# A change to a kernel

A Trainium2 kernel in raw Bass for eight cores. Each change is traced through the code before it is run; then its result is given, and at the end why.

## The inputs

The reference program's inputs, by name, type and shape, before any split over the cores:

~~~text
L0_attn_hidden_states: float32 [4, 2048, 2048]
L0_attn_w_q: float32 [128, 2048]
L0_attn_w_k: float32 [128, 2048]
L0_attn_w_v: float32 [128, 2048]
L0_attn_w_o: float32 [2048, 128]
L0_attn_gate: float32 [1]
L0_attn_M: float32 [128, 128]
L0_attn_z: float32 [128]
L0_ffn_w_gate: float32 [8192, 2048]
L0_ffn_w_up: float32 [8192, 2048]
L0_ffn_w_down: float32 [2048, 8192]
~~~

## The kernel

This version passes the check below. Parts that the changes do not touch are left out, as marked.

~~~python
import numpy as np
import concourse.bass as bass
import concourse.mybir as mybir
from concourse.bass_utils import run_bass_kernel_spmd
from contextlib import ExitStack
F32 = mybir.dt.float32
BF16 = mybir.dt.bfloat16
F16 = mybir.dt.float16
F8 = mybir.dt.float8e4
U16 = mybir.dt.uint16
Alu = mybir.AluOpType
Act = mybir.ActivationFunctionType
Axis = mybir.AxisListType
B, S, H, D, I = 4, 2048, 2048, 128, 8192
T = 1024
HT = T // 2
NC = H // 128
NG = I // 2048
EPS_ATT = 1e-6
EPS_LN = 1e-5
W_UNIT = 2.0 ** -14
A_UNIT = 2.0 ** -6
W_MAX = 6.0 * W_UNIT
A_MAX = 7.5 * A_UNIT
ROUND_512 = 1.5 * 2.0 ** 32
STICKY = 2.0 ** 110
TINY = 2.0 ** -100
SILU_SCALE = 2.0 ** 16
Y_SCALE = 2.0 ** 32
EXP_BITS = 0x7F80
ALL_BITS = 0x7FFF
KV_ORDER = (0, 1, 4, 5, 2, 3, 6, 7)
def units():
    order = [("gu", 0, t) for t in range(NC)]
    for g in range(NG):
        if g + 1 < NG:
            order += [("gu", g + 1, t) for t in range(NC)]
        order += [("dn", g, j) for j in range(NC // 2)]
    return order
UNITS = units()
NU = len(UNITS)
def gu_index(v):
    if 0 <= v < NU and UNITS[v][0] == "gu":
        return UNITS[v][1] * NC + UNITS[v][2]
    return None
def dn_index(v):
    if 0 <= v < NU and UNITS[v][0] == "dn":
        return (UNITS[v][1] * (NC // 2) + UNITS[v][2]) * 4
    return None
def gu_unit(n):
    return [v for v in range(NU) if gu_index(v) == n][0]
def dn_unit(e):
    return [v for v in range(NU) if dn_index(v) == e - e % 4][0]
LAST = (NG - 1) * NC * 2
DN_ALL = NG * NC * 2
def part_buffer(e):
    return (e // 2) % 2
def part_uses(e, b):
    return sum(1 for k in range(0, e - e % 2, 2) if part_buffer(k) == b)
def slots_to_quantize(u):
    if not 0 <= u < NU:
        return []
    kind, g, t = UNITS[u]
    if kind == "gu" and g > 0:
        return [(g - 1) * NC + t]
    if kind == "dn" and g == NG - 2:
        return [(NG - 1) * NC + 2 * t, (NG - 1) * NC + 2 * t + 1]
    return []
def build_program():
    nc = bass.Bass("TRN2", target_bir_lowering=False)
    xown = nc.dram_tensor("xown", [NC, 128, T], F32, kind="ExternalInput").ap()
    xprev = nc.dram_tensor("xprev", [NC, 128, T], F32, kind="ExternalInput").ap()
    wqA = nc.dram_tensor("wqA", [128, H], F32, kind="ExternalInput").ap()
    wkA = nc.dram_tensor("wkA", [128, H], F32, kind="ExternalInput").ap()
    wvA = nc.dram_tensor("wvA", [128, H], F32, kind="ExternalInput").ap()
    woA = nc.dram_tensor("woA", [128, H], F32, kind="ExternalInput").ap()
    Mm = nc.dram_tensor("Mm", [D, D], F32, kind="ExternalInput").ap()
    zv = nc.dram_tensor("zv", [D, 1], F32, kind="ExternalInput").ap()
    gate = nc.dram_tensor("gate", [128, 1], F32, kind="ExternalInput").ap()
    cflag = nc.dram_tensor("cflag", [128, 1], F32, kind="ExternalInput").ap()
    umask = nc.dram_tensor("umask", [128, 128], F32, kind="ExternalInput").ap()
    identf = nc.dram_tensor("identf", [128, 128], F32, kind="ExternalInput").ap()
    swapf = nc.dram_tensor("swapf", [128, 128], F32, kind="ExternalInput").ap()
    onesh = nc.dram_tensor("onesh", [128, 128], F32, kind="ExternalInput").ap()
    wgA = nc.dram_tensor("wgA", [NG, NC, 128, H], F32, kind="ExternalInput").ap()
    wuA = nc.dram_tensor("wuA", [NG, NC, 128, H], F32, kind="ExternalInput").ap()
    wdA = nc.dram_tensor("wdA", [NG, NC, 128, H], F32, kind="ExternalInput").ap()
    yout = nc.dram_tensor("y", [8, 128, H], F32, kind="ExternalOutput").ap()
    resd = nc.dram_tensor("resd", [NC // 2, 128, 8, 2, 128], F32, kind="Internal").ap()
    with ExitStack() as st:
        sem = lambda n: st.enter_context(nc.semaphore(n))
        sb = lambda n, shp, dt=F32: st.enter_context(nc.sbuf_tensor(n, shp, dt))
        XQ = sb("XQ", [128, NC * T], BF16)
        INTER = sb("INTER", [128, NC * T])
        IQ = sb("IQ", [128, NC * T], BF16)
        WST = [sb("WST0", [128, 4096]), sb("WST1", [128, 4096])]
        ABS = sb("ABS", [128, 4096], BF16)
        Y16 = sb("Y16", [128, 4096], F16)
        WQ = [sb("WQ0", [128, 4096], BF16), sb("WQ1", [128, 4096], BF16)]
        YB = sb("YB", [128, 2 * HT])
        IM = sb("IM", [128, 4 * T], BF16)
        IABS, IRUN, IEM, IINV = (IM[:, i * T:(i + 1) * T] for i in range(4))
        Q8 = sb("Q8", [128, T], F8)
        AM = [sb("AM0", [128, 256], BF16), sb("AM1", [128, 256], BF16)]
        AMX = sb("AMX", [128, 256], BF16)
        WEM = sb("WEM", [128, 256], BF16)
        WINV = sb("WINV", [128, 256], BF16)
        swapb = sb("swapb", [128, 128], BF16)
        bank = [st.enter_context(nc.psum_tensor(f"bank{i}", [128, 512], F32)) for i in range(8)]
        psP, psI = bank[6], bank[7]
        kvbank = lambda k: bank[k % 4][:, (k // 4) * 256:(k // 4 + 1) * 256]
        rbank = (bank[3], bank[4], bank[5], bank[7])
        turn_bank = lambda n: (bank[0], bank[3], bank[4], bank[5])[n % 4] if n < NC + 8 else psI
        islot = lambda t: INTER[:, t * T:(t + 1) * T]
        ihalf = lambda t, hf: INTER[:, t * T + hf * HT:t * T + (hf + 1) * HT]
        ps = lambda p: bank[p % 6]
        psG = lambda n, hf: ps(4 * gu_unit(n) + 2 * hf)
        psU = lambda n, hf: ps(4 * gu_unit(n) + 2 * hf + 1)
        psD = lambda e: ps(4 * dn_unit(e) + e % 4)
        hi_of = lambda ap: ap.bitcast(BF16).rearrange("p (n two) -> p n two", two=2)[:, :, 1]
        lo16 = lambda ap: ap.bitcast(U16).rearrange("p (n two) -> p n two", two=2)[:, :, 0]
        lobf = lambda ap: ap.bitcast(BF16).rearrange("p (n two) -> p n two", two=2)[:, :, 0]
        wtile = lambda v, i: WST[v % 2][:, i * 2048:(i + 1) * 2048]
        pair3 = lambda ap: ap.rearrange("p (i c m) -> p i c m", i=2, m=128)
        part = [YB[:], IM[:, 0:2 * T].bitcast(F32)]
        ypair = lambda e: part[part_buffer(e)]
        ypart = lambda e: ypair(e)[:, (e % 2) * HT:(e % 2 + 1) * HT]
        words = lambda a, n: IQ[:, 2 * a:2 * (a + n)].bitcast(F32)
        halfs = lambda a, n: IQ[:, 2 * a:2 * a + n]
        mwords = lambda a, n: IM[:, 2 * a:2 * (a + n)].bitcast(F32)
        mhalfs = lambda a, n: IM[:, 2 * a:2 * a + n]
        wat = [INTER[:, (8 + 2 * i) * T:(10 + 2 * i) * T] for i in range(4)]
        xbf = lambda c: XQ[:, c * T:(c + 1) * T]
        wkv, wqb, wob = IM, halfs(0, 2048), halfs(1024, 2048)
        sqT, skT = words(2048, 1024), words(3072, 1024)
        zeros = halfs(2048, 512)
        skm = [words(4096 + 128 * k, 128) for k in range(8)]
        v1m = [words(5120 + 130 * k, 129) for k in range(8)]
        mzs = [words(6160 + 258 * i, 258) for i in range(2)]
        psk = [words(6676 + 128 * i, 128) for i in range(2)]
        pv1 = [words(6932 + 130 * i, 129) for i in range(2)]
        xsum = words(6676, 1024)
        wsum, wmean = words(7700, 1), words(7701, 1)
        exq = [words(512 * i, 512) for i in range(2)]
        obf = halfs(0, 1024)
        msk = [mwords(128 * i, 128) for i in range(2)]
        mout = mwords(256, 128)
        obt = [mhalfs(384 + 64 * i, 128) for i in range(2)]
        den, rec, rgs = mwords(512, 2), mwords(514, 2), mwords(516, 2)
        mhi = [mhalfs(520 + 256 * i, 512) for i in range(2)]
        mlo = [mhalfs(1032 + 256 * i, 512) for i in range(2)]
        lsq = [words(a, 512) for a in (2048, 3072, 4096, 5120)]
        rstd = [words(2560, 512), words(4608, 512)]
        var = [words(3584, 512), words(5640, 512)]
        umask_s, onesh_s, swapf_s, ident_s = (YB[:, 128 * i:128 * (i + 1)] for i in range(4))
        gate_s, cflag_s, gs = YB[:, 512:513], YB[:, 513:514], YB[:, 514:516]
        identb = YB[:, 516:580].bitcast(BF16)
        negb = YB[:, 580:644].bitcast(BF16)
        pex = [YB[:, 644 + 128 * i:772 + 128 * i] for i in range(2)]
        turned = [words(a, 512) for a in (0, 512, 1024, 1536, 6656, 7168)]
        yt = INTER[:].rearrange("p (j k m) -> p j k m", k=8, m=256)
        sums = YB[:, 512:640]
        ysum = lambda k, s, j: sums[:, k * 16 + s * 8 + j:k * 16 + s * 8 + j + 1]
        junk = [YB[:, 256 * i:256 * (i + 1)] for i in range(2)]
        tot = [YB[:, 640 + 16 * b:644 + 16 * b] for b in range(4)]
        avg = [YB[:, 644 + 16 * b:648 + 16 * b] for b in range(4)]
        fvar = [YB[:, 648 + 16 * b:650 + 16 * b] for b in range(4)]
        fstd = [YB[:, 650 + 16 * b:652 + 16 * b] for b in range(4)]
        off = YB[:, 704:712]
        yres = [words(2048 * k, 2048) for k in range(4)] + [WST[k // 2][:, (k % 2) * 2048:(k % 2 + 1) * 2048] for k in range(4)]
        d_const = sem("d_const")
        d_turn = [sem(f"d_turn{i}") for i in range(6)]
        d_wat = [sem(f"d_wat{i}") for i in range(4)]
        d_x = [sem(f"d_x{c}") for c in range(NC)]
        d_w = [[sem(f"d_w{s}{i}") for i in range(2)] for s in range(2)]
        d_acc = [sem(f"d_acc{i}") for i in range(2)]
        d_rl = [sem(f"d_rl{j}") for j in range(NC // 2)]
        d_out = sem("d_out")
        wat_cast, w_sum, w_mean, cst_bf, neg_set, zero_set, gate_sig, gate_two = (
            sem("wat_cast"), sem("w_sum"), sem("w_mean"), sem("cst_bf"), sem("neg_set"), sem("zero_set"), sem("gate_sig"), sem("gate_two"))
        xp_cast, pkv_chunk, pk_exp, pk_min, pk_sig, pv_cp, s_mm, s_cp = (
            sem("xp_cast"), sem("pkv_chunk"), sem("pk_exp"), sem("pk_min"), sem("pk_sig"), sem("pv_cp"),
            sem("s_mm"), sem("s_cp"))
        v_ones, x_cast, x_add, x_mean, m_hi, m_lo, qk_mm, qk_exp, qk_min, qk_sig = (
            sem("v_ones"), sem("x_cast"), sem("x_add"), sem("x_mean"), sem("m_hi"), sem("m_lo"),
            sem("qk_mm"), sem("qk_exp"), sem("qk_min"), sem("qk_sig"))
        kv_mm, k_exp, k_min, k_sig, v_cp = sem("kv_mm"), sem("k_exp"), sem("k_min"), sem("k_sig"), sem("v_cp")
        a_mm, a_msk, st_mm, st_add, o_mm, o_den, o_rec, o_rg, o_mem, o_out, o_tr, o_cp = (
            sem("a_mm"), sem("a_msk"), sem("st_mm"), sem("st_add"), sem("o_mm"), sem("o_den"), sem("o_rec"),
            sem("o_rg"), sem("o_mem"), sem("o_out"), sem("o_tr"), sem("o_cp"))
        r_mm, r_ev, r_sq, ln_sum, ln_var, ln_rec, ln_std, ln_nrm = (
            sem("r_mm"), sem("r_ev"), sem("r_sq"), sem("ln_sum"), sem("ln_var"), sem("ln_rec"),
            sem("ln_std"), sem("ln_nrm"))
        x_abs, x_run, x_perm, x_max, x_em, x_inv, xq_y, xq_c, xq_o = (
            sem("x_abs"), sem("x_run"), sem("x_perm"), sem("x_max"), sem("x_em"), sem("x_inv"),
            sem("xq_y"), sem("xq_c"), sem("xq_o"))
        w_abs, w_stk, w_l1, w_l2, w_l3, w_am, w_perm, w_max, w_em, w_inv, w_y, w_mag, w_clip, w_q = (
            sem("w_abs"), sem("w_stk"), sem("w_l1"), sem("w_l2"), sem("w_l3"), sem("w_am"), sem("w_perm"),
            sem("w_max"), sem("w_em"), sem("w_inv"), sem("w_y"), sem("w_mag"), sem("w_clip"), sem("w_q"))
        gu_mm, i_silu, i_mul, i_abs, i_run, i_perm, i_max, i_em, i_inv = (
            sem("gu_mm"), sem("i_silu"), sem("i_mul"), sem("i_abs"), sem("i_run"), sem("i_perm"), sem("i_max"),
            sem("i_em"), sem("i_inv"))
        iq_y, iq_c, iq_o = sem("iq_y"), sem("iq_c"), sem("iq_o")
        dn_mm, dn_cp, dn_add = sem("dn_mm"), sem("dn_cp"), sem("dn_add")
        t_mm, t_cp = sem("t_mm"), sem("t_cp")
        y_sq, y_tot, y_avg, y_msq, y_var, y_rec, y_std, y_off, y_nrm_s, y_nrm_v = (
            sem("y_sq"), sem("y_tot"), sem("y_avg"), sem("y_msq"), sem("y_var"), sem("y_rec"), sem("y_std"),
            sem("y_off"), sem("y_nrm_s"), sem("y_nrm_v"))
        def multiplied(h, v):
            if gu_index(v) is not None:
                h.wait_ge(gu_mm, 2 * gu_index(v) + 2)
            else:
                h.wait_ge(dn_mm, dn_index(v) + 4)
        def down_read(h, n):
            h.wait_ge(dn_cp, min(n, LAST))
            if n > LAST:
                h.wait_ge(dn_add, 2 * (n - LAST))
        def bank_read(h, p):
            if p >= 0:
                if gu_index(p // 4) is not None:
                    h.wait_ge(i_mul, 2 * gu_index(p // 4) + (p % 4) // 2 + 1)
                else:
                    down_read(h, dn_index(p // 4) + p % 4 + 1)
        with nc.Block() as blk:
            @blk.sync
            def _(h):
                def load(v, i):
                    kind, g, t = UNITS[v]
                    if kind == "gu":
                        src = (wgA, wuA)[i][g, t]
                    else:
                        src = wdA[g, 2 * t + i]
                    if v >= 2:
                        h.wait_ge(w_y, 2 * (v - 2) + i + 1)
                    h.dma_start(out=wtile(v, i), in_=src).then_inc(d_w[v % 2][i], 16)
                def load_xp(c):
                    if c >= 8:
                        h.wait_ge(wat_cast, (c - 8) // 2 + 1)
                    h.dma_start(out=islot(c), in_=xprev[c]).then_inc(d_x[c], 16)
                h.dma_start(out=wat[0], in_=wkA).then_inc(d_wat[0], 16)
                h.dma_start(out=wat[1], in_=wvA).then_inc(d_wat[1], 16)
                load_xp(0)
                load_xp(1)
                h.dma_start(out=umask_s, in_=umask).then_inc(d_const, 16)
                h.dma_start(out=onesh_s, in_=onesh).then_inc(d_const, 16)
                h.dma_start(out=swapf_s, in_=swapf).then_inc(d_const, 16)
                h.dma_start(out=ident_s, in_=identf).then_inc(d_const, 16)
                h.dma_start(out=gate_s, in_=gate).then_inc(d_const, 16)
                h.dma_start(out=cflag_s, in_=cflag).then_inc(d_const, 16)
                for i in range(2):
                    h.dma_start(out=mzs[i][:, 0:128], in_=Mm).then_inc(d_const, 16)
                    h.dma_start(out=mzs[i][:, 128:129], in_=zv).then_inc(d_const, 16)
# ... lines 253 to 270 left out
                for n in range(2 * NC):
                    h.wait_ge(t_cp, n + 1)
                    c, hf = n % NC, n // NC
                    h.dma_start(out=resd[c // 2][:, 4 * hf:4 * hf + 4, c % 2, :],
                                in_=turned[n % 6].rearrange("p (k m) -> p k m", m=128)).then_inc(d_turn[n % 6], 16)
                for v in range(5, NU):
                    for i in range(2):
                        load(v, i)
                    if UNITS[v - 4][0] == "dn" and UNITS[v - 4][1] == NG - 2:
                        j = UNITS[v - 4][2]
                        e = (NG - 2) * NC * 2 + 4 * j
                        h.wait_ge(iq_y, (NG - 1) * NC + 2 * j + 2)
                        for k in (e, e + 2):
                            h.wait_ge(d_acc[part_buffer(k)], 16 * (part_uses(k, part_buffer(k)) + 1))
                        h.dma_start(out=yt[:, j], in_=resd[j].rearrange("p k i m -> p k (i m)")).then_inc(d_rl[j], 16)
                for n in range(16):
                    k, i = n // 2, n % 2
                    if k % 2 == 0:
                        h.wait_ge(y_nrm_s, k + i + 1)
                    else:
                        h.wait_ge(y_nrm_v, k + i)
                    h.dma_start(out=yout[k][:, i * T:(i + 1) * T], in_=yres[k][:, i * T:(i + 1) * T]).then_inc(d_out, 16)
                h.wait_ge(d_out, 16 * 16)
            @blk.tensor
            def _(h):
                def perm_weights(v):
                    h.wait_ge(w_am, v + 1)
                    if v >= 1:
                        h.wait_ge(w_max, v)
                    h.matmul(psP[:, (v % 2) * 256:(v % 2 + 1) * 256], swapb[:], AM[v % 2][:],
                             start=True, stop=True).then_inc(w_perm, 1)
                def perm_x(hf):
                    h.wait_ge(x_run, (hf + 1) * (NC - 1))
                    if hf > 0:
                        h.wait_ge(x_max, hf)
                    h.matmul(psI[:], swapb[:], IRUN[:, hf * HT:(hf + 1) * HT], start=True, stop=True).then_inc(x_perm, 1)
                def perm_inter(g, hf):
                    h.wait_ge(i_run, (g + 1) * (NC - 1))
                    if hf > 0 or g > 0:
                        h.wait_ge(i_max, 2 * g + hf)
                    h.matmul(psI[:], swapb[:], IRUN[:, hf * HT:(hf + 1) * HT], start=True, stop=True).then_inc(i_perm, 1)
                def turn(n):
                    c, hf = n % NC, n // NC
                    tb = turn_bank(n)
                    h.wait_ge(ln_nrm, n + 1)
                    if n >= NC + 8:
                        h.wait_ge(t_cp, n)
                    elif n >= 4:
                        h.wait_ge(t_cp, n - 3)
                    for q in range(4):
                        mm = h.transpose(tb[:, q * 128:(q + 1) * 128], ihalf(c, hf)[:, q * 128:(q + 1) * 128], ident_s)
                    mm.then_inc(t_mm, 1)
                def clear_kv():
                    for k in range(4):
                        h.matmul(bank[k][:], zeros[:, 0:128], zeros, start=True, stop=False)
# ... lines 326 to 328 left out
                for c in range(NC):
                    h.wait_ge(xp_cast, c + 1)
                    for k in range(8):
                        mm = h.matmul(kvbank(k), xbf(c)[:, k * 128:(k + 1) * 128], wkv[:, c * 256:(c + 1) * 256],
                                      start=False, stop=(c == NC - 1 and k >= 4))
                    mm.then_inc(pkv_chunk, 1)
                    if c == 7:
# ... lines 336 to 346 left out
                for c in range(NC):
# ... lines 348 to 355 left out
                    for k in range(8):
                        mm = h.matmul(kvbank(k), xbf(c)[:, k * 128:(k + 1) * 128], wkv[:, c * 256:(c + 1) * 256],
                                      start=False, stop=(c == NC - 1 and k >= 4))
                mm.then_inc(kv_mm, 1)
                h.wait_ge(qk_sig, 4)
# ... lines 361 to 363 left out
                for k in range(8):
                    sl = slice(k * 128, (k + 1) * 128)
                    h.wait_ge(k_sig, KV_ORDER.index(k) + 1)
                    h.wait_ge(v_cp, KV_ORDER.index(k) + 1)
# ... lines 368 to 431 left out
                for c in range(NC):
                    h.wait_ge(xq_o, c + 1)
                    for n, hf in ((0, 0), (0, 1), (1, 0)):
# ... lines 435 to 438 left out
                        if c == NC - 1:
                            mm.then_inc(gu_mm, 1)
                    if c < 8:
                        turn(NC + 8 + c)
                bank_read(h, 1)
                for c in range(NC):
                    xs = XQ[:, c * T + HT:c * T + 2 * HT]
                    h.matmul(psG(1, 1)[:], WQ[1][:, c * 128:(c + 1) * 128], xs, start=(c == 0), stop=(c == NC - 1))
                    mm = h.matmul(psU(1, 1)[:], WQ[1][:, 2048 + c * 128:2048 + (c + 1) * 128], xs,
                                  start=(c == 0), stop=(c == NC - 1))
                mm.then_inc(gu_mm, 1)
                for v in range(2, NU):
                    kind, g, t = UNITS[v]
                    wq = WQ[v % 2]
                    after_group = kind is not None and v > 0 and UNITS[v - 1][0] == "gu" and UNITS[v - 1][2] == NC - 1
                    h.wait_ge(w_q, v + 1)
                    if kind == "gu":
                        n = gu_index(v)
                        for hf in range(2):
                            bank_read(h, 4 * v + 2 * hf - 5)
                            for c in range(NC):
# ... lines 460 to 464 left out
                                if c == NC - 1:
                                    mm.then_inc(gu_mm, 1)
                                if hf == 1 and c == 1 and after_group:
                                    perm_inter(UNITS[v - 1][1], 0)
                                if hf == 1 and c == 8 and after_group:
                                    perm_inter(UNITS[v - 1][1], 1)
                                if hf == 1 and c == NC - 1 and v + 2 < NU:
                                    perm_weights(v + 2)
                    else:
                        e0 = dn_index(v)
                        src = IQ if g < NG - 1 else XQ
                        w3 = pair3(wq[:])
                        for b in range(4):
# ... lines 478 to 481 left out
                            for q in range(2):
                                k = 2 * b + q
                                dst = psD(e)[:, q * 256:(q + 1) * 256].rearrange("p (i m) -> p i m", i=2)
                                for c in range(NC):
                                    mm = h.matmul(dst, src[:, c * T + k * 128:c * T + (k + 1) * 128], w3[:, :, c, :],
                                                  start=(c == 0), stop=(c == NC - 1))
                                    if b == 2 and after_group and (q, c) == (0, 4):
                                        perm_inter(UNITS[v - 1][1], 0)
                                    if b == 2 and after_group and (q, c) == (1, 8):
                                        perm_inter(UNITS[v - 1][1], 1)
                                if b == 3 and q == 0 and v + 2 < NU:
                                    perm_weights(v + 2)
                            mm.then_inc(dn_mm, 1)
            @blk.scalar
            def _(h):
                def weight_abs(v, i):
                    h.wait_ge(d_w[v % 2][i], 16 * (v // 2 + 1))
                    if v >= 1:
                        h.wait_ge(w_am, v)
                    h.activation(ABS[:, i * 2048:(i + 1) * 2048], hi_of(wtile(v, i)), Act.Abs).then_inc(w_abs, 1)
                def weight_sticky(v, i):
                    h.activation(lobf(wtile(v, i)), lo16(wtile(v, i)), Act.Copy, scale=STICKY).then_inc(w_stk, 1)
                def silu(n, hf):
                    h.wait_ge(gu_mm, 2 * n + hf + 1)
                    if n >= NC:
                        h.wait_ge(iq_y, n - NC + 1)
                    elif n == 0 and hf == 0:
                        h.wait_ge(xq_y, NC)
                    h.activation(ihalf(n % NC, hf), psG(n, hf)[:], Act.Silu, scale=SILU_SCALE).then_inc(i_silu, 1)
                def inter_abs(n):
                    g, t = n // NC, n % NC
                    h.wait_ge(i_mul, 2 * n + 2)
                    if t == 0:
                        if g == 0:
                            h.wait_ge(x_inv, 2)
                        else:
                            h.wait_ge(i_inv, g)
                        if g >= 2:
                            h.wait_ge(d_acc[1], 16 * part_uses((g - 1) * 2 * NC, 1))
                        dst = IRUN
                    else:
                        if n >= 2:
                            h.wait_ge(i_run, g * (NC - 1) + t - 1)
                        if t == 1 and g >= 2:
                            h.wait_ge(d_acc[1], 16 * part_uses((g - 1) * 2 * NC, 1))
                        dst = IABS
                    h.activation(dst[:], hi_of(islot(t)), Act.Abs).then_inc(i_abs, 1)
                def down_copy(e):
                    h.wait_ge(dn_mm, e + 1)
                    b, g = part_buffer(e), e // (2 * NC)
                    if part_uses(e, b) > 0:
                        h.wait_ge(d_acc[b], 16 * part_uses(e, b))
                    if b == 1:
                        h.wait_ge(i_run, (g + 2) * (NC - 1))
                        h.wait_ge(i_inv, g + 2)
                    h.activation(ypart(e), psD(e)[:], Act.Copy, scale=Y_SCALE).then_inc(dn_cp, 1)
                def y_square(e):
                    j, b = (e - LAST) // 4, (e - LAST) % 4
                    if e == LAST:
                        h.wait_ge(d_acc[0], 16 * part_uses(LAST, 0))
                    for k in (2 * b, 2 * b + 1):
                        h.wait_ge(dn_add, 8 * j + k + 1)
                        if 8 * j + k >= 2:
                            h.wait_ge(y_sq, 8 * j + k - 1)
                        h.activation(junk[k % 2], yt[:, j, k, :], Act.Square, accum_out=ysum(k, 1, j)).then_inc(y_sq, 1)
                def turn_copy(n):
                    h.wait_ge(t_mm, n + 1)
                    if n >= 6:
                        h.wait_ge(d_turn[n % 6], 16 * (n // 6))
                    elif n < 4:
                        h.wait_ge(r_mm, 2 * NC)
                    h.activation(turned[n % 6], turn_bank(n)[:], Act.Copy).then_inc(t_cp, 1)
                def cast_xp(c):
                    h.wait_ge(d_x[c], 16)
                    h.activation(xbf(c), islot(c), Act.Copy).then_inc(xp_cast, 1)
                def square(n):
                    h.wait_ge(r_ev, n + 1)
                    if n >= 4:
                        h.wait_ge(ln_sum, n - 3)
                    h.activation(lsq[n % 4], ihalf(n % NC, n // NC), Act.Square).then_inc(r_sq, 1)
                def root(hf):
                    h.wait_ge(ln_rec, hf + 1)
                    h.activation(rstd[hf], var[hf], Act.Sqrt).then_inc(ln_std, 1)
                def norm_abs(hf, c):
                    n = hf * NC + c
                    h.wait_ge(ln_nrm, n + 1)
                    if c == 0:
                        dst = IRUN[:, hf * HT:(hf + 1) * HT]
                    else:
                        if c >= 3:
                            h.wait_ge(x_run, hf * (NC - 1) + c - 2)
                        elif hf > 0:
                            h.wait_ge(x_run, NC - 1)
                        dst = IABS[:, (c % 2) * HT:(c % 2 + 1) * HT]
                    h.activation(dst, hi_of(ihalf(c, hf)), Act.Abs).then_inc(x_abs, 1)
# ... lines 577 to 654 left out
                for v in range(3, NU + 2):
                    w, u = v - 2, v - 1
                    last = dn_index(w) is not None and dn_index(w) >= LAST
                    if gu_index(w) is not None:
                        silu(gu_index(w), 1)
                    elif dn_index(w) is not None and not last:
                        down_copy(dn_index(w) + 2)
                    if v + 1 < NU:
                        weight_abs(v + 1, 0)
                    if gu_index(w) is not None:
                        inter_abs(gu_index(w))
                    elif dn_index(w) is not None and not last:
                        down_copy(dn_index(w) + 3)
                    if v + 1 < NU:
                        weight_abs(v + 1, 1)
                    if gu_index(u) is not None:
                        silu(gu_index(u), 0)
                    elif dn_index(u) is not None and dn_index(u) < LAST:
                        down_copy(dn_index(u))
                    if last and w < NU - 1:
                        y_square(dn_index(w))
                        y_square(dn_index(w) + 1)
                    if v + 1 < NU:
                        weight_sticky(v + 1, 0)
                    if dn_index(u) is not None and dn_index(u) < LAST:
                        down_copy(dn_index(u) + 1)
                    if last and w < NU - 1:
                        y_square(dn_index(w) + 2)
                    if v + 1 < NU:
                        weight_sticky(v + 1, 1)
                    if last and w < NU - 1:
                        y_square(dn_index(w) + 3)
                y_square(DN_ALL - 4)
                for b in range(4):
# ... lines 689 to 692 left out
                    h.wait_ge(y_off, b + 1)
                    h.wait_ge(iq_o, NG * NC)
                    for i in range(2):
                        h.activation(yres[2 * b][:, i * T:(i + 1) * T].rearrange("p (j m) -> p j m", m=256),
# ... lines 697 to 699 left out
            def _(h):
                def tree1(v):
                    a = pair3(ABS[:])
                    h.wait_ge(w_abs, 2 * v + 2)
                    h.tensor_tensor(a[:, :, 0:8], a[:, :, 0:8], a[:, :, 8:16], Alu.max).then_inc(w_l1, 1)
                def tree2(v):
                    a = pair3(ABS[:])
                    h.wait_ge(w_l1, v + 1)
                    h.tensor_tensor(a[:, :, 0:4], a[:, :, 0:4], a[:, :, 4:8], Alu.max).then_inc(w_l2, 1)
                def tree3(v):
                    a = pair3(ABS[:])
                    h.wait_ge(w_l2, v + 1)
                    h.tensor_tensor(a[:, :, 0:2], a[:, :, 0:2], a[:, :, 2:4], Alu.max).then_inc(w_l3, 1)
                def tree4(v):
                    a = pair3(ABS[:])
                    h.wait_ge(w_l3, v + 1)
                    if v >= 2:
                        h.wait_ge(w_max, v - 1)
                        h.wait_ge(w_perm, v - 1)
                    h.tensor_tensor(AM[v % 2][:].rearrange("p (i m) -> p i m", m=128), a[:, :, 0], a[:, :, 1],
                                    Alu.max).then_inc(w_am, 1)
                def weight_max(v):
                    h.wait_ge(w_perm, v + 1)
                    h.scalar_tensor_tensor(AMX[:], AM[v % 2][:], TINY, psP[:, (v % 2) * 256:(v % 2 + 1) * 256],
                                           Alu.max, Alu.max).then_inc(w_max, 1)
                def weight_pow(v):
                    h.wait_ge(w_max, v + 1)
                    if v > 0:
                        h.wait_ge(w_q, v)
                    h.tensor_scalar(WINV[:].bitcast(U16), AMX[:].bitcast(U16), ALL_BITS, EXP_BITS,
                                    Alu.bitwise_xor, Alu.bitwise_and).then_inc(w_inv, 1)
                    h.tensor_single_scalar(WEM[:].bitcast(U16), AMX[:].bitcast(U16), EXP_BITS,
                                           Alu.bitwise_and).then_inc(w_em, 1)
                def weight_div(v, i):
                    h.wait_ge(w_inv, v + 1)
                    h.wait_ge(w_stk, 2 * v + i + 1)
                    inv = WINV[:, i * 128:(i + 1) * 128].unsqueeze(1).broadcast_to([128, NC, 128])
                    h.scalar_tensor_tensor(Y16[:, i * 2048:(i + 1) * 2048].rearrange("p (c m) -> p c m", m=128),
                                           wtile(v, i).rearrange("p (c m) -> p c m", m=128), W_UNIT * 2.0, inv,
                                           Alu.mult, Alu.mult).then_inc(w_y, 1)
                def weight_round(v):
                    h.wait_ge(w_y, 2 * v + 2)
                    h.tensor_scalar(Y16[:].bitcast(U16), Y16[:].bitcast(U16), ROUND_512, -ROUND_512,
                                    Alu.add, Alu.add).then_inc(w_mag, 1)
                def weight_clip(v):
                    h.wait_ge(w_mag, v + 1)
                    h.tensor_scalar(Y16[:], Y16[:], W_MAX, -W_MAX, Alu.min, Alu.max).then_inc(w_clip, 1)
                def weight_mul(v):
                    h.wait_ge(w_clip, v + 1)
                    h.wait_ge(w_em, v + 1)
                    if v >= 2:
                        multiplied(h, v - 2)
                    em = WEM[:].rearrange("p (i m) -> p i m", m=128).unsqueeze(2).broadcast_to([128, 2, NC, 128])
                    h.tensor_tensor(pair3(WQ[v % 2][:]), pair3(Y16[:]), em, Alu.mult).then_inc(w_q, 1)
                def x_scale(hf):
                    sl = slice(hf * HT, (hf + 1) * HT)
                    h.wait_ge(x_perm, hf + 1)
                    h.scalar_tensor_tensor(IRUN[:, sl], IRUN[:, sl], TINY, psI[:], Alu.max, Alu.max).then_inc(x_max, 1)
                    h.wait_ge(x_max, hf + 1)
                    h.tensor_single_scalar(IEM[:, sl].bitcast(U16), IRUN[:, sl].bitcast(U16), EXP_BITS,
                                           Alu.bitwise_and).then_inc(x_em, 1)
                    h.tensor_scalar(IINV[:, sl].bitcast(U16), IRUN[:, sl].bitcast(U16), ALL_BITS, EXP_BITS,
                                    Alu.bitwise_xor, Alu.bitwise_and).then_inc(x_inv, 1)
                def x_div(c):
                    h.wait_ge(x_inv, 2)
                    if c > 0:
                        h.wait_ge(xq_c, c)
                    h.scalar_tensor_tensor(Q8[:], islot(c), A_UNIT * 2.0, IINV[:], Alu.mult, Alu.mult,
                                           saturate=False).then_inc(xq_y, 1)
                def x_clip(c):
                    h.wait_ge(xq_y, c + 1)
                    h.tensor_scalar(xbf(c), Q8[:], A_MAX, -A_MAX, Alu.min, Alu.max).then_inc(xq_c, 1)
                def x_mul(c):
                    h.wait_ge(xq_c, c + 1)
                    h.wait_ge(x_em, 2)
                    h.tensor_tensor(xbf(c), xbf(c), IEM[:], Alu.mult).then_inc(xq_o, 1)
                def inter_scale(g):
                    for hf in range(2):
                        sl = slice(hf * HT, (hf + 1) * HT)
                        h.wait_ge(i_perm, 2 * g + hf + 1)
                        h.scalar_tensor_tensor(IRUN[:, sl], IRUN[:, sl], TINY, psI[:], Alu.max,
                                               Alu.max).then_inc(i_max, 1)
                    h.wait_ge(i_max, 2 * g + 2)
                    if g > 0:
                        h.wait_ge(iq_o, NC * g)
                    else:
                        h.wait_ge(xq_o, NC)
                    h.tensor_single_scalar(IEM[:].bitcast(U16), IRUN[:].bitcast(U16), EXP_BITS,
# ... lines 788 to 790 left out
                def inter_dst(k):
                    return (XQ if k // NC == NG - 1 else IQ)[:, (k % NC) * T:(k % NC + 1) * T]
                def inter_div(k):
                    h.wait_ge(i_inv, k // NC + 1)
                    if k > 0:
                        h.wait_ge(iq_c, k)
                    h.scalar_tensor_tensor(Q8[:], islot(k % NC), A_UNIT * 2.0, IINV[:], Alu.mult, Alu.mult,
                                           saturate=False).then_inc(iq_y, 1)
                def inter_clip(k):
                    g, t = k // NC, k % NC
                    h.wait_ge(iq_y, k + 1)
                    if t == 0 and 1 <= g < NG - 1:
                        h.wait_ge(dn_mm, 2 * NC * g)
                    if t == 0 and g == NG - 1:
                        h.wait_ge(gu_mm, 2 * NC * NG)
                    h.tensor_scalar(inter_dst(k), Q8[:], A_MAX, -A_MAX, Alu.min, Alu.max).then_inc(iq_c, 1)
                def inter_mul(k):
                    h.wait_ge(iq_c, k + 1)
                    h.wait_ge(i_em, k // NC + 1)
                    h.tensor_tensor(inter_dst(k), inter_dst(k), IEM[:], Alu.mult).then_inc(iq_o, 1)
                def mul(n, hf):
                    dst = ihalf(n % NC, hf)
                    h.wait_ge(i_silu, 2 * n + hf + 1)
                    h.tensor_tensor(dst, dst, psU(n, hf)[:], Alu.mult).then_inc(i_mul, 1)
                def run_max(n):
                    g, t = n // NC, n % NC
                    if t == 0:
                        return
                    h.wait_ge(i_abs, n + 1)
                    if t > 1:
                        h.wait_ge(i_run, g * (NC - 1) + t - 1)
                    h.tensor_tensor(IRUN[:], IRUN[:], IABS[:], Alu.max).then_inc(i_run, 1)
                def y_add(e):
                    j, b = (e - LAST) // 4, (e - LAST) % 4
                    h.wait_ge(dn_mm, e + 1)
                    h.wait_ge(d_rl[j], 16)
                    if e == LAST:
                        h.wait_ge(d_acc[0], 16 * part_uses(LAST, 0))
                    for q in range(2):
                        k = 2 * b + q
                        h.scalar_tensor_tensor(yt[:, j, k, :], psD(e)[:, q * 256:(q + 1) * 256], Y_SCALE, yt[:, j, k, :],
                                               Alu.mult, Alu.add, accum_out=ysum(k, 0, j)).then_inc(dn_add, 1)
                def y_statistics(b):
                    h.wait_ge(y_sq, 8 * (NC // 2) - 6 + 2 * b)
                    h.wait_ge(dn_add, 8 * (NC // 2) - 6 + 2 * b)
                    h.tensor_reduce(tot[b], sums[:, 32 * b:32 * (b + 1)].rearrange("p (r j) -> p r j", j=8), Axis.X,
                                    Alu.add).then_inc(y_tot, 1)
                    h.wait_ge(y_tot, b + 1)
                    h.tensor_single_scalar(avg[b], tot[b], 1.0 / H, Alu.mult).then_inc(y_avg, 1)
# ... lines 840 to 842 left out
                    h.wait_ge(y_msq, b + 1)
                    h.scalar_tensor_tensor(fvar[b], square, EPS_LN, tot[b][:, 0:2], Alu.add, Alu.subtract).then_inc(y_var, 1)
                    h.wait_ge(y_var, b + 1)
                    h.reciprocal(fvar[b], fvar[b]).then_inc(y_rec, 1)
                def y_result(b):
                    h.wait_ge(y_std, b + 1)
                    h.scalar_tensor_tensor(off[:, b:b + 1], avg[b][:, 0:1], -1.0, fstd[b][:, 0:1], Alu.mult,
                                           Alu.mult).then_inc(y_off, 1)
                    k = 2 * b + 1
                    for i in range(2):
                        h.tensor_scalar(yres[k][:, i * T:(i + 1) * T].rearrange("p (j m) -> p j m", m=256),
                                        yt[:, 4 * i:4 * i + 4, k, :], avg[b][:, 2:3], fstd[b][:, 1:2], Alu.subtract,
                                        Alu.mult).then_inc(y_nrm_v, 1)
                def quantize(v):
                    weight_max(v)
                    weight_pow(v)
                    weight_div(v, 0)
                    weight_div(v, 1)
                    weight_round(v)
                    weight_clip(v)
                def tree(v):
                    tree1(v)
                    tree2(v)
                    tree3(v)
                    tree4(v)
                def kv_sigma(i):
                    k = KV_ORDER[i]
                    h.wait_ge(k_exp, i + 1)
                    h.tensor_single_scalar(pex[i % 2], pex[i % 2], 1.0, Alu.min).then_inc(k_min, 1)
                    h.wait_ge(k_min, i + 1)
                    h.scalar_tensor_tensor(skm[k], kvbank(k)[:, 0:128], 0.0, pex[i % 2], Alu.max, Alu.add).then_inc(k_sig, 1)
                def scan(k):
                    pa, po = bank[4 + k % 2], bank[6 + k % 2]
# ... lines 876 to 881 left out
                    if k < 7:
# ... lines 883 to 885 left out
                        h.tensor_tensor(mzs[(k + 1) % 2][:, 129:258], mzs[k % 2][:, 129:258], pa[:, 256:385],
                                        Alu.add).then_inc(st_add, 1)
                    h.wait_ge(o_mm, k + 1)
                    h.tensor_single_scalar(den, po[:, 128:258:129], EPS_ATT, Alu.add).then_inc(o_den, 1)
                    h.wait_ge(o_den, k + 1)
                    h.reciprocal(rec, den).then_inc(o_rec, 1)
# ... lines 892 to 898 left out
                    h.scalar_tensor_tensor(obt[k % 2], po[:, 129:257], rgs[:, 1:2], mout, Alu.mult,
                                           Alu.add).then_inc(o_out, 1)
                def mean_low(hf):
                    h.wait_ge(m_hi, hf + 1)
                    h.tensor_tensor(mlo[hf], bank[1 + hf][:], mhi[hf], Alu.subtract).then_inc(m_lo, 1)
                def variance(hf):
                    h.wait_ge(ln_sum, (hf + 1) * NC)
                    h.tensor_single_scalar(var[hf], bank[1 + hf][:], EPS_LN, Alu.add).then_inc(ln_var, 1)
                    h.wait_ge(ln_var, hf + 1)
                    h.reciprocal(var[hf], var[hf]).then_inc(ln_rec, 1)
                def norm_run(hf, c):
                    n, sl = hf * (NC - 1) + c, slice(hf * HT, (hf + 1) * HT)
                    h.wait_ge(x_abs, hf * NC + c + 1)
                    if c > 1:
                        h.wait_ge(x_run, n - 1)
                    h.tensor_tensor(IRUN[:, sl], IRUN[:, sl], IABS[:, (c % 2) * HT:(c % 2 + 1) * HT],
                                    Alu.max).then_inc(x_run, 1)
# ... lines 916 to 929 left out
                h.wait_ge(gate_sig, 1)
                h.tensor_scalar(gs[:, 1:2], gs[:, 0:1], -1.0, 1.0, Alu.mult, Alu.add).then_inc(gate_two, 1)
                tree(0)
                quantize(0)
# ... lines 934 to 936 left out
                h.wait_ge(d_wat[3], 16)
                h.tensor_reduce(wsum, wat[3], Axis.X, Alu.add).then_inc(w_sum, 1)
                h.wait_ge(w_sum, 1)
                h.tensor_single_scalar(wmean, wsum, 1.0 / H, Alu.mult).then_inc(w_mean, 1)
# ... lines 941 to 945 left out
                for k in range(8):
# ... lines 947 to 951 left out
                    h.scalar_tensor_tensor(psk[k % 2], kvbank(k)[:, 0:128], 0.0, pex[k % 2], Alu.max,
                                           Alu.add).then_inc(pk_sig, 1)
                h.wait_ge(s_mm, 8)
                h.tensor_single_scalar(mzs[0][:, 129:258], bank[4][:, 0:129], cflag_s, Alu.mult).then_inc(s_cp, 1)
                for c in range(1, NC):
# ... lines 957 to 959 left out
                    for hf in range(2):
                        acc_x = xsum[:, hf * HT:(hf + 1) * HT]
                        if c > 1:
                            h.wait_ge(x_add, 2 * (c - 2) + hf + 1)
                        h.tensor_tensor(acc_x, ihalf(0, hf) if c == 1 else acc_x, ihalf(c, hf), Alu.add).then_inc(x_add, 1)
                for n in range(4):
                    dst = (sqT, skT)[n % 2][:, (n // 2) * HT:(n // 2 + 1) * HT]
                    h.wait_ge(qk_exp, n + 1)
                    h.tensor_single_scalar(exq[n % 2], exq[n % 2], 1.0, Alu.min).then_inc(qk_min, 1)
                    h.wait_ge(qk_min, n + 1)
                    h.scalar_tensor_tensor(dst, bank[4 + n][:], 0.0, exq[n % 2], Alu.max, Alu.add).then_inc(qk_sig, 1)
                h.wait_ge(gate_two, 1)
                for i in range(4):
# ... lines 973 to 980 left out
                for n in range(2 * NC):
                    dst = ihalf(n % NC, n // NC)
                    h.wait_ge(r_mm, n + 1)
                    h.tensor_tensor(dst, dst, rbank[n % 4][:], Alu.add).then_inc(r_ev, 1)
                tree(2)
                quantize(2)
# ... lines 987 to 1009 left out
                for v in range(3, NU + 2):
                    w, u = v - 2, v - 1
                    slots = slots_to_quantize(u)
                    group_ends = gu_index(w) is not None and gu_index(w) % NC == NC - 1
                    if gu_index(w) is not None:
                        mul(gu_index(w), 1)
                    if group_ends:
# ... lines 1017 to 1024 left out
                            tree2(v + 1)
                        inter_scale(gu_index(w) // NC)
                        if v + 1 < NU:
                            tree3(v + 1)
                        for k in slots[:1]:
                            inter_div(k)
                        if v + 1 < NU:
                            tree4(v + 1)
                        for k in slots[:1]:
                            inter_clip(k)
                        if v < NU:
                            weight_round(v)
                        for k in slots[:1]:
                            inter_mul(k)
                        for k in slots[1:]:
                            inter_div(k)
                        if v < NU:
                            weight_clip(v)
                        for k in slots[1:]:
                            inter_clip(k)
                        if v < NU:
                            weight_mul(v)
                        for k in slots[1:]:
                            inter_mul(k)
                    else:
                        if v < NU:
                            weight_max(v)
                        for k in slots[:1]:
                            inter_div(k)
                        if v < NU:
                            weight_pow(v)
                        for k in slots[:1]:
                            inter_clip(k)
                        if v < NU:
                            weight_div(v, 0)
                        if dn_index(w) is not None and dn_index(w) >= LAST and w < NU - 1:
                            y_add(dn_index(w) + 3)
                        for k in slots[:1]:
                            inter_mul(k)
                        for k in slots[1:]:
                            inter_div(k)
                        if v + 1 < NU:
                            tree1(v + 1)
                        for k in slots[1:]:
                            inter_clip(k)
                        if v < NU:
                            weight_div(v, 1)
                        if v + 1 < NU:
                            tree2(v + 1)
                        if gu_index(w) is not None:
                            run_max(gu_index(w))
                        for k in slots[1:]:
                            inter_mul(k)
                        if v + 1 < NU:
                            tree3(v + 1)
                        if v < NU:
                            weight_round(v)
                        if v + 1 < NU:
                            tree4(v + 1)
                        if v < NU:
                            weight_clip(v)
                            weight_mul(v)
                    if gu_index(u) is not None:
                        mul(gu_index(u), 0)
                    elif dn_index(u) is not None and LAST <= dn_index(u) and u < NU - 1:
                        for e in range(dn_index(u), dn_index(u) + 3):
                            y_add(e)
                y_add(DN_ALL - 4)
                for b in range(4):
                    y_statistics(b)
                    if b < 3:
                        y_add(DN_ALL - 3 + b)
                    y_result(b)
            @blk.gpsimd
            def _(h):
                for i in range(6):
                    h.wait_ge(d_turn[i], 16 * len(range(i, 2 * NC, 6)))
                for e in range(0, LAST, 2):
                    j, b = (e // 4) % (NC // 2), (e // 2) % 2
                    if e >= 2 * NC and j == 0 and b == 0:
                        for i in range(2):
                            h.wait_ge(d_acc[i], 16 * part_uses(e, i))
                    h.wait_ge(dn_cp, e + 2)
                    h.dma_start(out=resd[j][:, 4 * b:4 * b + 4].rearrange("p k i m -> p (k i m)"), in_=ypair(e),
                                accum_op=Alu.add).then_inc(d_acc[b], 16)
    return nc
_NC_CACHE = [None]
def rows_of_h(a):
    a = a.reshape((64, 2, 16) + a.shape[1:])
    return np.moveaxis(a, (2, 1, 0), (0, 1, 2)).reshape((16, 128) + a.shape[3:])
def kernel(L0_attn_hidden_states, L0_attn_w_q, L0_attn_w_k, L0_attn_w_v, L0_attn_w_o,
           L0_attn_gate, L0_attn_M, L0_attn_z, L0_ffn_w_gate, L0_ffn_w_up, L0_ffn_w_down):
    f = lambda a: np.asarray(a, dtype=np.float32)
    x = f(L0_attn_hidden_states).reshape(B * S, H)
    xT = [np.ascontiguousarray(rows_of_h(x[c * T:(c + 1) * T].T)) for c in range(8)]
    proj = lambda w: np.ascontiguousarray(rows_of_h(f(w).T).transpose(1, 0, 2).reshape(128, H))
    wqA, wkA, wvA = proj(L0_attn_w_q), proj(L0_attn_w_k), proj(L0_attn_w_v)
    woA = np.ascontiguousarray(rows_of_h(f(L0_attn_w_o)).transpose(2, 0, 1).reshape(128, H))
    Mm = np.ascontiguousarray(f(L0_attn_M))
    zz = np.ascontiguousarray(f(L0_attn_z).reshape(D, 1))
    gate = np.ascontiguousarray(np.broadcast_to(f(L0_attn_gate).reshape(1, 1), (128, 1)))
    def up_tiles(w):
        w = f(w).reshape(NG, 64, 2, 16, 64, 2, 16)
        return np.ascontiguousarray(w.transpose(0, 3, 5, 4, 6, 2, 1)).reshape(NG, NC, 128, H)
    def down_tiles(w):
        w = f(w).reshape(64, 2, 16, NG, 64, 2, 16)
        return np.ascontiguousarray(w.transpose(3, 2, 5, 4, 6, 1, 0)).reshape(NG, NC, 128, H)
    wgA, wuA, wdA = up_tiles(L0_ffn_w_gate), up_tiles(L0_ffn_w_up), down_tiles(L0_ffn_w_down)
    umask = np.ascontiguousarray(np.triu(np.ones((128, 128), dtype=np.float32)))
    ident = np.eye(128, dtype=np.float32)
    swap = np.ascontiguousarray(np.roll(ident, 64, axis=0))
    onesh = np.full((128, 128), 1.0 / H, dtype=np.float32)
    zeros_x = np.zeros((NC, 128, T), dtype=np.float32)
    cf1 = np.ones((128, 1), dtype=np.float32)
    cf0 = np.zeros((128, 1), dtype=np.float32)
    if _NC_CACHE[0] is None:
        _NC_CACHE[0] = build_program()
    nc = _NC_CACHE[0]
    in_maps = []
    for c in range(8):
        in_maps.append({
            "xown": xT[c], "xprev": xT[c - 1] if c % 2 == 1 else zeros_x,
            "wqA": wqA, "wkA": wkA, "wvA": wvA, "woA": woA, "Mm": Mm, "zv": zz, "gate": gate,
            "cflag": cf1 if c % 2 == 1 else cf0, "umask": umask, "identf": ident, "swapf": swap, "onesh": onesh,
            "wgA": wgA, "wuA": wuA, "wdA": wdA,
        })
    res = run_bass_kernel_spmd(nc, in_maps, core_ids=list(range(8)))
    out = []
    for r in res.results:
        y = np.asarray(r["y"]).reshape(T, 16, 2, 64)
        out.append(y.transpose(0, 3, 2, 1).reshape(T, H))
    return np.concatenate(out, axis=0).reshape(B, S, H)
~~~

## The check

Each version is built for the chip and then run in the instruction-level simulator with its race detector on. The run must end, and the outputs must be finite and agree with the reference within bounds. A version can fail by a data race, a semaphore race, a deadlock, NaN or inf, wrong values, a read of memory that it has not written, or a refusal by the build. The simulator fills memory that was never written with NaN and refuses most reads of bytes that still belong to an earlier tile.

## Change 1, to the kernel above

~~~diff
--- before.py
+++ after.py
@@ -87,6 +87,7 @@
     wdA = nc.dram_tensor("wdA", [NG, NC, 128, H], F32, kind="ExternalInput").ap()
     yout = nc.dram_tensor("y", [8, 128, H], F32, kind="ExternalOutput").ap()
     resd = nc.dram_tensor("resd", [NC // 2, 128, 8, 2, 128], F32, kind="Internal").ap()
+    partd = nc.dram_tensor("partd", [NG - 2, NC // 2, 128, 8, 2, 128], F32, kind="Internal").ap()
     with ExitStack() as st:
         sem = lambda n: st.enter_context(nc.semaphore(n))
         sb = lambda n, shp, dt=F32: st.enter_context(nc.sbuf_tensor(n, shp, dt))
@@ -174,6 +175,7 @@
         d_x = [sem(f"d_x{c}") for c in range(NC)]
         d_w = [[sem(f"d_w{s}{i}") for i in range(2)] for s in range(2)]
         d_acc = [sem(f"d_acc{i}") for i in range(2)]
+        d_def = sem("d_def")
         d_rl = [sem(f"d_rl{j}") for j in range(NC // 2)]
         d_out = sem("d_out")
         wat_cast, w_sum, w_mean, cst_bf, neg_set, zero_set, gate_sig, gate_two = (
@@ -1097,16 +1099,30 @@
                     y_result(b)
             @blk.gpsimd
             def _(h):
-                for i in range(6):
-                    h.wait_ge(d_turn[i], 16 * len(range(i, 2 * NC, 6)))
                 for e in range(0, LAST, 2):
-                    j, b = (e // 4) % (NC // 2), (e // 2) % 2
-                    if e >= 2 * NC and j == 0 and b == 0:
+                    g, j, b = e // (2 * NC), (e // 4) % (NC // 2), (e // 2) % 2
+                    rows = slice(4 * b, 4 * b + 4)
+                    h.wait_ge(dn_cp, e + 2)
+                    if g < NG - 2:
+                        h.dma_start(out=partd[g, j][:, rows].rearrange("p k i m -> p (k i m)"),
+                                    in_=ypair(e)).then_inc(d_acc[b], 16)
+                    else:
+                        h.wait_ge(d_def, 16 * ((NG - 2) * (NC // 2)))
+                        h.dma_start(out=resd[j][:, rows].rearrange("p k i m -> p (k i m)"), in_=ypair(e),
+                                    accum_op=Alu.add).then_inc(d_acc[b], 16)
+                    if g < NG - 2 and e % (2 * NC) == 2 * NC - 2:
+                        if g == 0:
+                            for i in range(6):
+                                h.wait_ge(d_turn[i], 16 * len(range(i, 2 * NC, 6)))
                         for i in range(2):
-                            h.wait_ge(d_acc[i], 16 * part_uses(e, i))
-                    h.wait_ge(dn_cp, e + 2)
-                    h.dma_start(out=resd[j][:, 4 * b:4 * b + 4].rearrange("p k i m -> p (k i m)"), in_=ypair(e),
-                                accum_op=Alu.add).then_inc(d_acc[b], 16)
+                            h.wait_ge(d_acc[i], 16 * (part_uses(e, i) + (1 if part_buffer(e) == i else 0)))
+                        for k in range(NC // 2):
+                            h.wait_ge(gu_mm, 2 * ((g + 2) * NC + 2 * k) + 1)
+                            if g > 0:
+                                h.wait_ge(d_def, 16 * ((g - 1) * (NC // 2) + k + 1))
+                            h.dma_start(out=resd[k].rearrange("p k i m -> p (k i m)"),
+                                        in_=partd[g, k].rearrange("p k i m -> p (k i m)"),
+                                        accum_op=Alu.add).then_inc(d_def, 16)
     return nc
 _NC_CACHE = [None]
 def rows_of_h(a):
~~~

### Trace

1. Hunks in diff order.
   - Hunk 1 adds DRAM `partd` [2, 8, 128, 8, 2, 128].
   - Hunk 2 adds one semaphore, `d_def`.
   - Hunk 3 rewrites the gpsimd block. Groups 0 and 1 store `ypair(e)` plainly to `partd`, then after each group eight DRAM-to-DRAM accumulates go into `resd[k]`, paced by `gu_mm` and counted on `d_def`. Group 2 accumulates `ypair(e)` straight into `resd`. The `d_turn` waits move to the end of group 0, and the group-start `d_acc` waits go.

2. Numbers. NC=16, NG=4, LAST=96, NU=96. Unit order: gu0 is 0–15, gu1 16–31, dn0 32–39, gu2 40–55, dn1 56–63, gu3 64–79, dn2 80–87, dn3 88–95. The gpsimd loop has e = 0, 2, …, 94, so g runs 0, 1, 2. `partd` indices g = 0, 1 stay in range.

3. Shapes and legality. `partd[g, j][:, rows]` is [128, 4, 2, 128], flattened to [128, 1024], against `ypair(e)` [128, 1024] F32. `partd[g, k]` and `resd[k]` flatten to [128, 2048]. Both ends of the new accumulate are F32 DRAM, and accumulating DMAs belong to GpSimd in the Trainium skill's DMA page, so the engine is right. Each destination names every element once.

4. Is `partd` written before it is read? At e=30 the waits are `part_uses(30, 0)` = 8 and `part_uses(30, 1) + 1` = 7+1 = 8, so both `d_acc` reach 128. At e=62 the values are 16 and 15+1 = 16, so 256. These are all the stores issued so far on each semaphore, so the whole group has landed. Every j from 0 to 7 and both row halves are covered: e=0 gives j=0,b=0; e=14 gives j=3,b=1; e=30 gives j=7,b=1.

5. Can two `d_acc[b]` DMAs mix their increments? Take e=0 and e=4, both in buffer 0. `down_copy(4)` waits `d_acc[0]` ≥ 16, and the gpsimd needs `dn_cp` ≥ 6 before issuing e=4. So the e=0 transfer is fully counted first. One transfer per buffer is in flight, and partial counts on `d_acc` remain exact.

6. Is `resd` initialised before its first accumulate? The `d_turn` totals over the 32 stores are awaited at g=0's end, before k=0. The first touch of `resd` by gpsimd is now that accumulate, so moving the wait leaves it in front.

7. Deadlock? For g=0 the `gu_mm` targets are 2·(32+2k)+1: 65 at k=0, 93 at k=7, the last met in unit 54. Gu2's own needs on gpsimd are `inter_abs` at group 2, `d_acc[1]` ≥ 16·8, which is supplied by DMAs issued before the section. The first item that needs a store issued after the section is `down_copy(36)`, in unit 57, needing the e=32 store, which follows the k=7 accumulate at unit 54. For g=1 the targets run 97 to 125, the last in unit 78, before dn2 at unit 80. `gu_mm` ends at 128. No cycle appears.

8. Now `d_def`. Group 0 issues
   `h.dma_start(out=resd[k]..., accum_op=Alu.add).then_inc(d_def, 16)` for k = 0..7. Between these issues only `gu_mm` is awaited, with `if g > 0` skipping the `d_def` wait. Does anything order accumulate 0's completion before accumulate 1's issue? `gu_mm` is raised by matmuls, which do not depend on any deferred DMA. No engine other than gpsimd waits on `d_def`. So by the ordering in the code, all eight accumulates of group 0 may be outstanding at once.

9. Group 1, k=0 then waits `d_def` ≥ 16·((1−1)·8+0+1) = 16, intending "accumulate (0, 0) has landed". The eight DMAs have 128 possible increments on that semaphore. The Trainium skill's DMA page states that a DMA's 16 counts come from engines finishing independently, and that two in-flight DMAs sharing a semaphore can fill one another's count. Thus, going by `d_def` alone, 16 could be reached with, say, 15 counts of (0, 0) and one of (0, 1), while one engine of (0, 0) is still open. Issue order on the one SWDGE queue alone gives no such completion order; the page says nothing orders DMAs across the engines.

10. Middle trip: g=1, k=3 waits 64, with (1, 0) to (1, 2) issued before it on the same semaphore. Last trip: k=7 waits 128, while (1, 0)..(1, 6) may add to it.

11. Memory is concerned too. Accumulate (1, k) reads and rewrites `resd[k]`, as (0, k) does. The DMA page says an addition falling between the read and the write is lost.

12. The remaining place: group 2 waits `d_def` ≥ 16·16 = 256, the total of all sixteen deferred DMAs, so this one is exact. The sync load of `resd[j]` waits `d_acc` at 16·(part_uses+1) for e=64+4j and e+2, after that total, so `yt` sees finished sums. The old group-start `d_acc` waits are replaced by steps 4 and 12 for their purposes.

13. Reuse of IM by buffer 1: `inter_abs` at group 2 and group 3 still awaits `d_acc[1]` of 128 and 256, counts raised by the new plain stores. That closes.

14. Weighing. Shapes, coverage, liveness and the final total hold. The likely fault is the partial-count wait on shared `d_def` in group 1. The wait is met before the dependent DMA is issued, so a semaphore race is expected to be reported first, a data race on `resd` second. Values would probably be right in the simulated timing. Residual doubt lies in whether the detector treats DMAs of one queue as completing in order.

Verdict before the run: it fails with a semaphore race (chance of passing: 15 in 100).

### Result

The version was refused by the build.

~~~text
AssertionError: dma_start(accum_op=add): each DMA descriptor would accumulate 16384 source elements, over the DGE compute engine's limit of 2048 (NEURON_ISA_TPB_DMA_MAX_CCE_ELEMENT); on TRN2 such a descriptor aborts, hangs or returns wrong sums. Pass max_dma_last_dim=8192 (bytes) or smaller to split the rows.
  line 1157, in kernel: _NC_CACHE[0] = build_program()
  line 1100, in build_program: @blk.gpsimd
  line 1123, in _: h.dma_start(out=resd[k].rearrange("p k i m -> p (k i m)"),
~~~

## Trying a fix

The build refuses the new DRAM-to-DRAM accumulate. `partd[g, k]` and `resd[k]` are each one contiguous block of 128·2048 = 262144 floats. The message's 16384 equals that block divided by 16, so the 2048-element rows were likely merged and cut for sixteen engines. The limit is 2048 elements per descriptor. The kept `ypair(e)` accumulates have SBUF rows of 1024. A repair must cut the descriptors: 8192 bytes is 2048 F32 elements, and one argument keeps the transfer whole. Steps 8 to 10 already questioned another place: group 1 waits for 16·(k+1) on `d_def` while eight DMAs share it. The full 128 proves group 0 landed, and one wait for that total can stand before group 1's first accumulate.

~~~diff
--- before.py
+++ after.py
@@ -1117,11 +1117,11 @@
                         for i in range(2):
                             h.wait_ge(d_acc[i], 16 * (part_uses(e, i) + (1 if part_buffer(e) == i else 0)))
+                        if g > 0:
+                            h.wait_ge(d_def, 16 * g * (NC // 2))
                         for k in range(NC // 2):
                             h.wait_ge(gu_mm, 2 * ((g + 2) * NC + 2 * k) + 1)
-                            if g > 0:
-                                h.wait_ge(d_def, 16 * ((g - 1) * (NC // 2) + k + 1))
                             h.dma_start(out=resd[k].rearrange("p k i m -> p (k i m)"),
                                         in_=partd[g, k].rearrange("p k i m -> p (k i m)"),
-                                        accum_op=Alu.add).then_inc(d_def, 16)
+                                        accum_op=Alu.add, max_dma_last_dim=8192).then_inc(d_def, 16)
     return nc
 _NC_CACHE = [None]
~~~

Descriptors of 2048 elements meet the limit exactly. The wait for 128 is exact, since only group 0's eight DMAs can have raised `d_def` by then, and group 2's 256 remains the total of all sixteen. The eight accumulates of group 0 that raise `d_def` to 128 are all issued on gpsimd before this wait, so the earlier wait closes no cycle. The remaining risks are how the split treats the merged access pattern and a further fault that the refusal hid. Both look smaller than the chance of a clean run. Chance of passing: 82 in 100.

The patched version passed the check.

The run confirms that `max_dma_last_dim=8192` cures the refusal; the patched version was not run on a chip. The `d_def` wait for 128 was not tested alone, so its need is not proven by the run. The deferred accumulates and their `gu_mm` pacing stay.

## Why change 1 failed

The rule that decides the refusal is a cap of 2048 source elements per accumulating descriptor, which the Trainium skill's DMA page also gives as the CCE maximum for trn2. Before the change, every accumulate read `ypair(e)` from SBUF in separate partition rows of 1024 elements, each under the cap. The message counts 16384 elements for each descriptor of the new accumulate; that the contiguous rows were merged and cut for sixteen engines is inferred from that number.

The second rule is that of steps 9 to 11: a wait on a semaphore that several DMAs in flight share can be met by a mixture of their increments, unless each increment that it does not count is ordered after the wait or after the increments that it counts. Going by `d_def` alone, nothing orders the later accumulates of group 0 in either way. By `d_def` alone the wait for 16·(k+1) was not exact.

On a chip. The build refuses this version, so no program exists and nothing reaches a chip.

The trace in hindsight. Step 3 went wrong. It flattened both ends to [128, 2048], confirmed F32, the engine and unique destination elements, and judged the accumulate legal. It never compared elements per descriptor with the CCE maximum. Step 14 built on that gap and forecast a semaphore race, where the build refused the version before any race could be looked for.

The recounts in steps 4, 7 and 13 hold. The partial-count wait of steps 8 to 11 played no part in the refusal. The patched version replaces it by the wait for 128, but no printed run shows how the check treats it, since the refused version never ran.

To carry over. For every accumulating DMA, compare the source elements per descriptor with the 2048-element CCE limit. Where the source and the destination are both contiguous in DRAM, the written row length is not enough, since the rows may be merged and then split over 16 engines.
